# A change to a kernel

A Trainium2 kernel in raw Bass for eight cores. Each change is traced through the code before it is run; then its result is given, and at the end why.

## The inputs

From the reference program:

~~~python
kernel_name = 'mk_adj_preln_d2_adj_512_b2dbd4'
~~~

The reference program's inputs, by name, type and shape, before any split over the cores:

~~~text
x: float32 [64, 256, 512]
adj: float32 [256, 256]
L0_gnn_Wq: float32 [512, 512]
L0_gnn_bq: float32 [512]
L0_gnn_Wk: float32 [512, 512]
L0_gnn_bk: float32 [512]
L0_gnn_Wv: float32 [512, 512]
L0_gnn_bv: float32 [512]
L0_gnn_Wo: float32 [512, 512]
L0_gnn_bo: float32 [512]
L1_gnn_weight: float32 [512, 512]
L1_gnn_bias: float32 [512]
~~~

## The kernel

This version passes the check below. Parts that the changes do not touch are left out, as marked.

~~~python
from contextlib import ExitStack
import numpy as np
import concourse.bass as bass
from concourse import mybir
from concourse.bacc import Bacc
from concourse.bass_utils import run_bass_kernel_spmd
F32 = mybir.dt.float32
F32R = mybir.dt.float32r
ALU = mybir.AluOpType
ACT = mybir.ActivationFunctionType
P = 128
EPS = 1e-5
MASK = 1e9
HUGE = 3.0e38
def adjacency_layers(nc, x, adj, Wq, bq, Wk, bk, Wv, bv, Wo, bo, W1, b1, out):
    NB, N, D = x.shape
    H = 8
    HD = D // H
    NT = N // P
    DC = D // P
    PAIRS = H // 2
    LAST = NB * PAIRS - 1
    RING = 5
    SCALE = 1.0 / HD ** 0.5
    WARM, KEEP_WARM = 28, 4
    W1_STEP = 6
    assert HD * 2 == P and PAIRS == DC and NT == 2 and N * 2 == D and SCALE == 0.125 and NB >= 6
    FRONT, BACK, ALL_K = range(0, DC // 2), range(DC // 2, DC), range(DC)
    def product_of(g):
        i, c = divmod(g, PAIRS)
        early = {0: ("v0", 0, ALL_K), 1: ("v0", 1, ALL_K), 2: ("v", 1, FRONT), 3: ("v", 1, BACK),
                 4: ("wo", 0, FRONT), 5: ("wo", 0, BACK), 6: ("v", 2, FRONT), 7: ("v", 2, BACK),
                 8: ("wo", 1, FRONT), 9: ("wo", 1, BACK)}
        if g in early:
            return early[g]
        if i == NB - 1 and c >= 1:
            return [("wo", i - 1, FRONT), ("wo", i - 1, BACK), ("w1", i - 2, ALL_K)][c - 1]
        return [("v", i, ALL_K), ("wo", i - 1, ALL_K), ("y", i - 2, range(NT)), ("w1", i - 2, ALL_K)][c]
    def finished_in(g):
        kind, n, chunks = product_of(g)
        return (kind, n) if chunks[-1] == (NT if kind == "y" else DC) - 1 else None
    HALVES_OF_FRONTS = 2 * (sum(3 if n in (0, 1) else 1 for n in range(NB - 2)) + 2)
    BEFORE = {}
# ... lines 44 to 48 left out
    with ExitStack() as ctx:
        def sb(name, shape, dt=F32):
            return ctx.enter_context(nc.sbuf_tensor(name, shape, dt))
        def sem(name):
            return ctx.enter_context(nc.semaphore(name))
        def split_pair(name, shape):
            return sb(name + "_hi", shape, F32R), sb(name + "_lo", shape, F32R)
        wq, wk, wv, wo, w1 = (split_pair(n, [P, DC, D]) for n in ("wq", "wk", "wv", "wo", "w1"))
        adjT = split_pair("adjT", [P, NT, N])
        mask = sb("mask", [P, NT, N])
        obias = sb("obias", [P, D])
        ident = sb("ident", [P, P])
# ... lines 61 to 68 left out
        adjn = xr[:, RING - 1, 0, :].rearrange("p (t m) -> p t m", t=NT)
        h = sb("h", [P, NT, D])
        hT = split_pair("hT", [P, DC, N])
        K_HI, K_LO, Q_HI, Q_LO = range(4)
        qk = sb("qk", [P, 2, 4, N], F32R)
# ... lines 74 to 77 left out
        prob = sb("prob", [P, 2, NT, N])
        total = sb("total", [P, 2 * NT])
        rtotal = sb("rtotal", [P, 2 * NT])
        pT = split_pair("pT", [P, 2, NT, N])
# ... lines 82 to 88 left out
        def bank(name):
            return ctx.enter_context(nc.psum_tensor(name, [P, 512], F32))
        dense = [bank(f"dense{b}") for b in range(4)]
        score = [bank(f"score{e}") for e in range(2)]
        probT = [bank(f"probT{e}") for e in range(2)]
        def banks_of(kind, n):
            if kind in ("ht", "adj") or (kind, n) in (("wo", NB - 1), ("w1", NB - 1)):
                return score
            if kind == "qk":
                return probT if n == 1 else dense[0:2]
            if (kind, n) in (("y", NB - 3), ("w1", NB - 3), ("y", NB - 1)):
                return dense[0:2]
            return dense[2:4]
# ... lines 102 to 105 left out
        adj_loaded, bias_loaded, bo_loaded, b1_loaded = (sem(n) for n in ("adj_loaded", "bias_loaded", "bo_loaded", "b1_loaded"))
        WHOLE = slice(0, DC)
        COLS = [(WHOLE, slice(c * P, (c + 1) * P)) for c in range(PAIRS)]
        CHUNKS = [(slice(c, c + 1), slice(0, D)) for c in range(DC)]
        ROWS = [(slice(0, DC // 2), slice(0, D)), (slice(DC // 2, DC), slice(0, D))]
        x_stage = xr[:, 2:4, :, :].rearrange("p a b d -> p (a b) d")
        WEIGHTS = {
# ... lines 113 to 124 left out
        bias_turned, bias_cols_ready, bias_ready = sem("bias_turned"), sem("bias_cols_ready"), sem("bias_ready")
        def hT_of(n):
            if n != 1:
                return hT
            return tuple(w1[0][:, k * NT:(k + 1) * NT, :].rearrange("p a (b n) -> p (a b) n", n=N) for k in range(2))
        def yT_of(n):
            return hT if n == NB - 2 else yT
        KINDS = ("qk", "v0", "v", "wo", "ht", "adj", "w1", "y")
        filled = {k: sem(f"{k}_filled") for k in KINDS}
        hi_done = {k: sem(f"{k}_hi_done") for k in ("qk", "v0", "v", "ht", "adj", "y")}
        drained = {k: sem(f"{k}_drained") for k in KINDS}
        half_through = {k: sem(f"{k}_half_through") for k in KINDS + ("turn", "attend")}
        score_filled, logit_ready, exp_done = sem("score_filled"), sem("logit_ready"), sem("exp_done")
        rtotal_ready, prob_ready = sem("rtotal_ready"), sem("prob_ready")
        probT_filled, pT_hi_done, pT_ready = sem("probT_filled"), sem("pT_hi_done"), sem("pT_ready")
        attn_filled, orest_ready, omain_ready = sem("attn_filled"), sem("orest_ready"), sem("omain_ready")
        oT_hi_done, oT_ready = sem("oT_hi_done"), sem("oT_ready")
        stats1, mv1_ready, rs1_ready, h_ready, xc_ready = (sem(n) for n in ("stats1", "mv1_ready", "rs1_ready", "h_ready", "xc_ready"))
# ... lines 143 to 145 left out
        def f32(ap):
            return ap.bitcast(F32)
        def flat(ap):
            return ap.rearrange("p a b -> p (a b)")
        def half_of(e):
            return slice(e * HD, (e + 1) * HD)
        block = ctx.enter_context(nc.Block())
        WIDE = {("ht", 0), ("qk", 0), ("qk", 1), ("wo", NB - 1), ("w1", NB - 2), ("y", NB - 1), ("w1", NB - 1)}
        def count_of(n, part):
            return 2 * n + part + 1
        def v_count(i):
            return count_of(i - 1, 1)
        LAST_PIECES = [(0, slice(0, D), score[0][:, :]), (1, slice(0, N), score[1][:, 0:N]), (1, slice(N, D), probT[0][:, 0:N])]
        def filled_count(kind, n, part):
            if kind == "v":
                return v_count(n)
            return count_of(n, part) if (kind, n) in WIDE else count_of(n, 1)
        def chunks_of(part):
            return slice(2 * part, 2 * part + 2)
        @block.sync
        def _(sp):
            def load_x(b):
                sp.dma_start(xr[:, b % RING, :, :], x[b].rearrange("(t p) d -> p t d", p=P)).then_inc(x_loaded[b % RING], 16)
            def load_w(name, k):
                _, source, _, staged, pieces = WEIGHTS[name]
                rows, cols = pieces[k]
                sp.dma_start(staged[:, rows, cols], source.rearrange("(c p) n -> p c n", p=P)[:, rows, cols]).then_inc(w_loaded[name][k], 16)
            sp.dma_start(xr[:, 0, 0, :], x[0, 0:P, :]).then_inc(x0_first_loaded, 16)
            sp.dma_start(xr[:, 0, 1, :], x[0, P:N, :]).then_inc(x_loaded[0], 16)
            load_w("wq", 0)
            load_w("wk", 0)
            for n, b in enumerate((bq, bk, bv)):
                sp.dma_start(bias_rows[n * DC:(n + 1) * DC, :], b.rearrange("(c p) -> c p", p=P)).then_inc(bias_loaded, 16)
            load_w("wq", 1)
            load_w("wk", 1)
            sp.dma_start(adjn[:, :, :], adj.rearrange("(t p) m -> p t m", p=P)).then_inc(adj_loaded, 16)
            load_w("wq", 2)
            load_w("wk", 2)
            load_w("wv", 0)
            load_w("wv", 1)
            load_x(1)
            load_w("wq", 3)
            load_w("wk", 3)
            def load_w_after(name, before):
                for k in range(len(w_lo[before])):
                    sp.wait_ge(w_lo[before][k], 1)
                for k in range(DC):
                    load_w(name, k)
            def store_out(b):
                sp.wait_ge(drained["w1"], b * NT + NT)
                sp.dma_start(out[b].rearrange("(t p) d -> p t d", p=P), xr[:, b % RING, :, :]).then_inc(x_stored[b % RING], 16)
            load_w_after("wo", "wq")
            load_w_after("w1", "wk")
            for k in range(len(w_lo["wv"])):
                sp.wait_ge(w_lo["wv"][k], 1)
            load_x(2)
            load_x(3)
            for g in range(1, LAST):
                i, c = divmod(g, PAIRS)
                if g == 3:
                    sp.wait_ge(mask_ready, 1)
                    sp.wait_ge(filled["adj"], 2)
                    load_x(RING - 1)
                if c == 0 and i >= 3:
                    store_out(i - 3)
                if c == 0 and i >= 3 and i - 3 + RING < NB:
                    sp.wait_ge(x_stored[(i - 3) % RING], ((i - 3) // RING) * 16 + 16)
                    load_x(i - 3 + RING)
            for b in range(NB - 3, NB - 1):
                store_out(b)
            b = NB - 1
            for k, (t, columns, acc) in enumerate(LAST_PIECES):
                sp.wait_ge(drained["w1"], b * NT + k + 1)
                sp.dma_start(out[b, t * P:(t + 1) * P, columns], xr[:, b % RING, t, columns]).then_inc(last_stored, 16)
            for r in range(RING):
                sp.wait_ge(x_stored[r], 16 * len(range(r, NB - 1, RING)))
            sp.wait_ge(last_stored, len(LAST_PIECES) * 16)
# ... lines 223 to 230 left out
            def scales(mv, mv_ready, ve, var_ready, rs, rs_ready, n, tiles):
                own = slice(tiles[0], tiles[-1] + 1)
                pool.wait_ge(mv_ready, n * NT + tiles[-1] + 1)
                pool.tensor_tensor(ve[:, own], mv[:, own, 1], eps[:, own], ALU.add).then_inc(var_ready, len(tiles))
                pool.wait_ge(var_ready, n * NT + tiles[-1] + 1)
                pool.tensor_tensor(rs[:, own], ve[:, own], nhalf[:, own], ALU.pow).then_inc(rs_ready, len(tiles))
            def shifts(mv, rs, rs_ready, nm, nm_ready, n, tiles):
                pool.wait_ge(rs_ready, n * NT + tiles[-1] + 1)
                for t in tiles:
                    pool.tensor_scalar(nm[:, t:t + 1], mv[:, t, 0:1], rs[:, t:t + 1], -1.0, ALU.mult, ALU.mult).then_inc(nm_ready, 1)
            def weight_lo(name, k):
                w, _, _, staged, pieces = WEIGHTS[name]
                rows, cols = pieces[k]
                pool.wait_ge(w_hi[name][k], 1)
                pool.tensor_tensor(w[1][:, rows, cols], staged[:, rows, cols], f32(w[0][:, rows, cols]),
                                   ALU.subtract).then_inc(w_lo[name][k], 1)
            def oT_lo(g):
                pool.wait_ge(oT_hi_done, g + 1)
                c = g % PAIRS
                pool.tensor_tensor(oT[1][:, c, :], omain[:, :], f32(oT[0][:, c, :]), ALU.subtract).then_inc(oT_ready, 1)
            def add_bo(n):
                pool.wait_ge(h_ready, (n + 1) * NT)
                for t in range(NT):
                    pool.tensor_tensor(xr[:, n % RING, t, :], xr[:, n % RING, t, :], obias[:, :], ALU.add).then_inc(xc_ready, 1)
            def add_b1(n):
                pool.wait_ge(z_ready, (n + 1) * NT)
                for t in range(NT):
                    pool.tensor_tensor(xr[:, n % RING, t, :], xr[:, n % RING, t, :], b1bias, ALU.add).then_inc(xb_ready, 1)
            def h2_lo(n):
                pool.wait_ge(h2_hi_done, (n + 1) * NT)
                for t in range(NT):
                    pool.tensor_tensor(h2[1][:, t, :], z[:, t, :], f32(h2[0][:, t, :]), ALU.subtract).then_inc(h2_ready, 1)
# ... lines 263 to 317 left out
        def _(act):
            def weight_hi(name, k):
                w, _, scale, staged, pieces = WEIGHTS[name]
                rows, cols = pieces[k]
                act.wait_ge(w_loaded[name][k], 16)
                act.activation(w[0][:, rows, cols], staged[:, rows, cols], ACT.Copy, scale=scale).then_inc(w_hi[name][k], 1)
            def hi_of(kind, n, part):
                acc = banks_of(kind, n)[part]
                act.wait_ge(filled[kind], filled_count(kind, n, part))
                if kind == "qk":
                    c, ring = n % PAIRS, n % 2
                    if n >= 2:
                        act.wait_ge(score_filled, (n - 1) * 2)
                    bias = bias_cols[:, DC + c:DC + c + 1] if part == 1 else bqs[:, c:c + 1]
                    act.activation(qk[:, ring, K_HI if part == 1 else Q_HI, :], acc[:, 0:N], ACT.Identity,
                                   bias=bias).then_inc(hi_done[kind], 1)
                elif kind == "v0":
                    act.activation(v[:, 0, part, n * PAIRS:(n + 1) * PAIRS, 0, :], acc[:, 0:N].rearrange("p (h d) -> p h d", h=PAIRS),
                                   ACT.Copy).then_inc(hi_done[kind], 1)
                elif kind == "v":
                    act.activation(v[:, n % 2, part, :, 0, :], acc[:, :].rearrange("p (h d) -> p h d", h=H), ACT.Copy).then_inc(hi_done[kind], 1)
                elif kind == "ht":
                    act.activation(flat(hT_of(n)[0][:, chunks_of(part), :]), acc[:, :], ACT.Relu).then_inc(hi_done[kind], 1)
                elif kind == "adj":
                    act.activation(adjT[0][:, part, :], acc[:, 0:N], ACT.Copy).then_inc(hi_done[kind], 1)
                elif kind == "y":
                    act.activation(flat(yT_of(n)[0][:, chunks_of(part), :]), acc[:, :], ACT.Copy).then_inc(hi_done[kind], 1)
            def hi_of_both(kind, n):
                if kind in hi_done:
                    for part in range(2):
                        hi_of(kind, n, part)
            def pT_hi(g):
                act.wait_ge(probT_filled, (g + 1) * 2)
                for e in range(2):
                    act.activation(flat(pT[0][:, e, :, :]), probT[e][:, :], ACT.Copy).then_inc(pT_hi_done, 1)
            def orest_of(g):
                act.wait_ge(attn_filled, (g + 1) * 2)
                for e in range(2):
                    act.activation(orest[half_of(e), :], probT[e][HD:P, 0:N], ACT.Copy).then_inc(orest_ready, 1)
            def oT_hi(g):
                act.wait_ge(omain_ready, (g + 1) * 2)
                act.activation(oT[0][:, g % PAIRS, :], omain[:, :], ACT.Copy).then_inc(oT_hi_done, 1)
            def normalised(n, t):
                act.wait_ge(nm2_ready, n * NT + t + 1)
                act.activation(z[:, t, :], xr[:, n % RING, t, :], ACT.Relu, bias=nm2[:, t:t + 1], scale=rs2[:, t:t + 1]).then_inc(z_ready, 1)
            def h2_hi(n, t):
                act.wait_ge(z_ready, n * NT + t + 1)
                act.activation(h2[0][:, t, :], z[:, t, :], ACT.Relu).then_inc(h2_hi_done, 1)
            act.wait_ge(nm1_ready, 1)
            act.activation(h[:, 0, :], xr[:, 0, 0, :], ACT.Identity, bias=nm1[:, 0:1], scale=rs1[:, 0:1]).then_inc(h_first_ready, 1)
# ... lines 368 to 381 left out
            for g in range(LAST + 1):
# ... lines 383 to 385 left out
                if g >= 2:
                    if c == 2 and i >= 1:
                        if i == NB - 1:
                            act.wait_ge(half_through["wo"], HALVES_OF_FRONTS)
                        else:
                            act.wait_ge(filled["wo"], i * 2)
# ... lines 392 to 441 left out
        def _(dve):
            def lo(out_lo, acc, hi, inc, op0=ALU.add):
                return dve.scalar_tensor_tensor(out=out_lo, in0=acc, scalar=0.0, in1=hi, op0=op0,
                                                op1=ALU.subtract).then_inc(inc, 1)
            def weight_lo(name, k):
                w, _, scale, staged, pieces = WEIGHTS[name]
                rows, cols = pieces[k]
                dve.wait_ge(w_hi[name][k], 1)
                dve.scalar_tensor_tensor(out=w[1][:, rows, cols], in0=staged[:, rows, cols], scalar=scale,
                                         in1=f32(w[0][:, rows, cols]), op0=ALU.mult, op1=ALU.subtract).then_inc(w_lo[name][k], 1)
            def mean_variance(st, stats, mv, mv_ready, n, tiles):
                dve.wait_ge(stats, n * NT + tiles[-1] + 1)
                for t in tiles:
                    dve.bn_aggr(mv[:, t, :], st[:, t, :]).then_inc(mv_ready, 1)
            def statistics1(n):
                dve.wait_ge(x_loaded[n % RING], (n // RING) * 16 + 16)
                for t in range(NT):
                    dve.bn_stats(st1[:, t, :], xr[:, n % RING, t, :]).then_inc(stats1, 1)
            def statistics2(n):
                dve.wait_ge(drained["wo"], (n + 1) * 2)
                dve.wait_ge(z_ready, n * NT)
                for t in range(NT):
                    dve.bn_stats(st2[:, t, :], xr[:, n % RING, t, :]).then_inc(stats2, 1)
            def normalise(dst, src, mv, rs, rs_ready, done, n):
                dve.wait_ge(rs_ready, (n + 1) * NT)
                for t in range(NT):
                    dve.tensor_scalar(dst[:, t, :], src[:, t, :], mv[:, t, 0:1], rs[:, t:t + 1],
                                      ALU.subtract, ALU.mult).then_inc(done, 1)
            def drain(kind, n, part):
                acc = banks_of(kind, n)[part]
                if kind in hi_done:
                    dve.wait_ge(hi_done[kind], count_of(n - 1 if kind == "v" else n, part))
                else:
                    dve.wait_ge(filled[kind], filled_count(kind, n, part))
                if kind == "qk":
                    c, ring = n % PAIRS, n % 2
# ... lines 478 to 482 left out
                    heads = slice(n * PAIRS, (n + 1) * PAIRS)
                    lo(v[:, 0, part, heads, 1, :], acc[:, 0:N].rearrange("p (h d) -> p h d", h=PAIRS),
                       f32(v[:, 0, part, heads, 0, :]), drained[kind])
                elif kind == "v":
                    lo(v[:, n % 2, part, :, 1, :], acc[:, :].rearrange("p (h d) -> p h d", h=H),
                       f32(v[:, n % 2, part, :, 0, :]), drained[kind])
                elif kind == "ht":
                    lo(flat(hT_of(n)[1][:, chunks_of(part), :]), acc[:, :], flat(f32(hT_of(n)[0][:, chunks_of(part), :])), drained[kind], op0=ALU.max)
                elif kind == "adj":
                    lo(adjT[1][:, part, :], acc[:, 0:N], f32(adjT[0][:, part, :]), drained[kind])
                elif kind == "y":
                    lo(flat(yT_of(n)[1][:, chunks_of(part), :]), acc[:, :], flat(f32(yT_of(n)[0][:, chunks_of(part), :])), drained[kind])
                else:
                    dve.wait_ge({"wo": xc_ready, "w1": xb_ready}[kind], count_of(n, part))
                    dve.tensor_tensor(xr[:, n % RING, part, :], acc[:, :], xr[:, n % RING, part, :], ALU.add).then_inc(drained[kind], 1)
            def drain_both(kind, n):
                for part in range(2):
                    drain(kind, n, part)
            def row_sums(g, e):
                dve.wait_ge(exp_done, (g * 2 + e + 1) * NT)
                dve.reciprocal(rtotal[:, e * NT:(e + 1) * NT], total[:, e * NT:(e + 1) * NT]).then_inc(rtotal_ready, 1)
            def pT_lo(g, e):
                dve.wait_ge(pT_hi_done, g * 2 + e + 1)
                lo(flat(pT[1][:, e, :, :]), probT[e][:, :], flat(f32(pT[0][:, e, :, :])), pT_ready)
            def h2_lo(n, t):
                dve.wait_ge(h2_hi_done, n * NT + t + 1)
                lo(h2[1][:, t, :], z[:, t, :], f32(h2[0][:, t, :]), h2_ready, op0=ALU.max)
            def omain_of(g):
                c = g % PAIRS
                dve.wait_ge(orest_ready, (g + 1) * 2)
                if g >= 1:
                    dve.wait_ge(oT_ready, g)
                for e in range(2):
                    own = half_of(e)
                    dve.scalar_tensor_tensor(out=omain[own, :], in0=probT[e][0:HD, 0:N],
                                             scalar=bias_cols[own, 2 * DC + c:2 * DC + c + 1], in1=orest[own, :],
                                             op0=ALU.add, op1=ALU.add).then_inc(omain_ready, 1)
            dve.memset(f32(warm), 0.0).then_inc(warm_ready, 1)
            dve.wait_ge(x0_first_loaded, 16)
# ... lines 522 to 526 left out
            dve.wait_ge(rs1_ready, NT)
            dve.tensor_scalar(h[:, 1, :], xr[:, 0, 1, :], mv1[:, 1, 0:1], rs1[:, 1:2], ALU.subtract, ALU.mult).then_inc(h_ready, NT)
            weight_lo("wq", 0)
            drain("ht", 0, 0)
            drain("ht", 0, 1)
            weight_lo("wk", 0)
            dve.wait_ge(bias_turned, 1)
            dve.tensor_copy(bias_cols[:, :], probT[1][:, 0:3 * DC]).then_inc(bias_cols_ready, 1)
            dve.wait_ge(bias_cols_ready, 1)
            dve.tensor_scalar(bqs[:, :], bias_cols[:, 0:DC], -SCALE, None, ALU.mult).then_inc(bias_ready, 1)
            weight_lo("wq", 1)
            drain("qk", 0, 0)
            weight_lo("wk", 1)
            dve.wait_ge(adj_loaded, 16)
            dve.tensor_scalar(mask[:, :, :], adjn[:, :, :], 1.0, -MASK, ALU.subtract, ALU.mult).then_inc(mask_ready, 1)
            drain("qk", 0, 1)
            weight_lo("wq", 2)
            dve.wait_ge(mask_ready, 1)
            def logits(g, e):
                for t in range(NT):
                    k = e * NT + t
                    dve.tensor_tensor_reduce(
                        out=logit[:, e, t, :], in0=score[e][:, t * N:(t + 1) * N], in1=mask[:, t, :],
                        scale=1.0, scalar=HUGE, op0=ALU.add, op1=ALU.min,
                        accum_out=low[:, k:k + 1]).then_inc(logit_ready, 1)
# ... lines 552 to 622 left out
        def _(pe):
            SPLIT = ((0, 0), (0, 1), (1, 0))
            HIGH, LOW = ((0, 0), (1, 0)), ((0, 1),)
            def cols(k, width=P):
                return slice(k * width, (k + 1) * width)
            halves = dict.fromkeys(half_through, 0)
            def through(mm, kind):
                mm.then_inc(half_through[kind], 1)
                halves[kind] += 1
            def swap(kind):
                pe.wait_ge(half_through[kind], halves[kind])
            def weight_there(name, k):
                pe.wait_ge(w_hi[name][k], 1)
                pe.wait_ge(w_lo[name][k], 1)
            def wide(acc, stationary, moving, chunk, first, last):
                for n, (s, m) in enumerate(SPLIT):
                    mm = pe.matmul(acc, stationary[s][:, chunk[0], chunk[1]], moving[m][:, chunk[0], :],
                                   start=first and n == 0, stop=last and n == 2)
                return mm
            def qk_phase(n, phase, chunks):
                c = n % PAIRS
                accs = banks_of("qk", n)
                if phase == 0 and chunks[0] == 0:
                    if n < len(COLS):
                        weight_there("wq", n)
                        weight_there("wk", n)
                    if c == 0:
                        pe.wait_ge(drained["ht"], count_of(n // PAIRS, 1))
                    pe.wait_ge(drained["qk"], count_of(0 if n == 2 else n - 1, 1))
                if phase == 1 and chunks[0] == 0:
                    swap("qk")
                for k in chunks:
                    for s, m in SPLIT:
                        for side in range(2):
                            own, part = half_of(side), side ^ phase
                            mm = pe.matmul(accs[part][:, 0:N], (wq, wk)[part][s][own, k, cols(c)], hT_of(n // PAIRS)[m][own, k, :],
                                           start=(phase == 0 and k == 0 and (s, m) == SPLIT[0]), stop=(phase == 1 and k == DC - 1 and (s, m) == SPLIT[-1]))
                            if k == DC - 1 and (s, m) == SPLIT[-1]:
                                if phase == 1:
                                    mm.then_inc(filled["qk"], 1)
                                else:
                                    through(mm, "qk")
            def rows_phase(kind, n, phase, chunks, swapped=True):
                accs = banks_of(kind, n)
                front = chunks[0] == 0
                if phase == 0 and front:
                    if (kind, n) == ("y", NB - 3):
                        pe.wait_ge(drained["qk"], count_of(LAST, 1))
                    elif (kind, n) == ("w1", NB - 3):
                        pe.wait_ge(drained["y"], count_of(NB - 3, 1))
                    elif (kind, n) == ("wo", NB - 1):
                        pe.wait_ge(logit_ready, (LAST + 1) * 2 * NT)
                    elif (kind, n) == ("y", NB - 2):
                        pe.wait_ge(drained["wo"], count_of(NB - 2, 1))
                    else:
                        before, m = BEFORE[(kind, n)]
                        pe.wait_ge(drained[before], v_count(m) if before == "v" else count_of(m, 1))
                if kind == "y" and phase == 0:
                    if n == 0:
                        pe.wait_ge(drained["adj"], count_of(0, 1))
                    pe.wait_ge(h2_ready, count_of(n, 1))
                if phase == 1 and swapped or phase == 0 and not front:
                    swap(kind)
                last = phase == 1 and chunks[-1] == (NT if kind == "y" else DC) - 1
                for j in range(2 if kind == "y" else 1):
                    for k in chunks:
                        if phase == 0 and kind == "wo":
                            if n == 0:
                                weight_there("wo", k)
                            pe.wait_ge(oT_ready, n * PAIRS + k + 1)
                        if phase == 0 and kind == "w1":
                            if n == 0:
                                weight_there("w1", k)
                            if k % 2 == 0:
                                pe.wait_ge(drained["y"], count_of(n, k // 2))
                        for s, m in SPLIT:
                            for side in range(2):
                                own, part = half_of(side), side ^ phase
                                closes = k == chunks[-1] and (s, m) == SPLIT[-1] and j == (1 if kind == "y" else 0)
                                begins = phase == 0 and k == 0 and (s, m) == SPLIT[0]
                                if kind == "v":
                                    acc, stationary, moving = accs[part][:, :], hT_of(n)[s][own, k, cols(part)], wv[m][own, k, :]
                                elif kind == "wo":
                                    acc, stationary, moving = accs[part][:, :], oT[s][own, k, cols(part)], wo[m][own, k, :]
                                elif kind == "w1":
                                    acc, stationary, moving = accs[part][:, :], yT_of(n)[s][own, k, cols(part)], w1[m][own, k, :]
                                else:
                                    acc, stationary, moving = accs[part][:, cols(j, N)], h2[s][own, k, cols(2 * part + j)], adjT[m][own, k, :]
                                mm = pe.matmul(acc, stationary, moving, start=begins and j == 0, stop=closes and last, skip_group_check=(kind == "y"))
                                if closes and last:
                                    mm.then_inc(filled[kind], 1)
                                elif closes and (phase == 0 or chunks in (FRONT, BACK[0:1])):
                                    through(mm, kind)
            def v0_phase(half, phase, terms, chunks, begins=False, ends=False):
                accs = banks_of("v0", half)
                for k in chunks:
                    if half == 0 and phase == 0 and k % 2 == 0:
                        pe.wait_ge((w_lo if terms == LOW else w_hi)["wv"][k // 2], 1)
                    for s, m in terms:
                        for side in range(2):
                            own, part = half_of(side), side ^ phase
                            mm = pe.matmul(accs[part][:, 0:N], hT[s][own, k, cols(part)], wv[m][own, k, cols(half, N)],
                                           start=(begins and k == 0 and (s, m) == terms[0]), stop=(ends and k == DC - 1 and (s, m) == terms[-1]))
                            if k == DC - 1 and (s, m) == terms[-1]:
                                if ends:
                                    mm.then_inc(filled["v0"], 1)
                                else:
                                    through(mm, "v0")
            def adj_phase(phase):
                if phase == 0:
                    pe.wait_ge(adj_loaded, 16)
                    pe.wait_ge(logit_ready, 3 * 2 * NT)
                else:
                    swap("adj")
                for t in range(NT):
                    for side in range(2):
                        own, part = half_of(side), side ^ phase
                        mm = pe.transpose(score[part][:, t * P + side * HD:t * P + (side + 1) * HD],
                                          adjn[own, t, cols(part)], ident[own, own])
                        if t == NT - 1:
                            if phase == 1:
                                mm.then_inc(filled["adj"], 1)
                            else:
                                through(mm, "adj")
            def product_phase(g, phase):
                kind, n, chunks = product_of(g)
                if kind == "v0":
                    if phase == 0:
                        pe.wait_ge(drained["v0"], count_of(0, 1))
                    else:
                        swap("v0")
                    return v0_phase(n, phase, HIGH + LOW, chunks, begins=(phase == 0), ends=(phase == 1))
                rows_phase(kind, n, phase, chunks)
            def ht_phase(n, phase):
                if phase == 0:
                    pe.wait_ge(h_ready, (n + 1) * NT)
                    pe.wait_ge(logit_ready, ((n - 1) * PAIRS + 2) * 2 * NT)
                else:
                    swap("ht")
                for j in range(2):
                    for t in range(NT):
                        for side in range(2):
                            own, part = half_of(side), side ^ phase
                            mm = pe.transpose(score[part][:, j * N + t * P + side * HD:j * N + t * P + (side + 1) * HD],
                                              h[own, t, cols(2 * part + j)], ident[own, own])
                            if j == 1 and t == NT - 1:
                                if phase == 1:
                                    mm.then_inc(filled["ht"], 1)
                                else:
                                    through(mm, "ht")
            def turn_phase(g, phase):
                if phase == 0:
                    if g == 0:
                        pe.wait_ge(drained["qk"], count_of(1, 1))
                    else:
                        pe.wait_ge(omain_ready, g * 2)
                    pe.wait_ge(prob_ready, (g + 1) * 2)
                else:
                    swap("turn")
                for t in range(NT):
                    for m in range(NT):
                        for side in range(2):
                            own, e = half_of(side), side ^ phase
                            mm = pe.transpose(probT[e][:, m * N + t * P + side * HD:m * N + t * P + (side + 1) * HD],
                                              prob[own, e, t, cols(m)], ident[own, own])
                            if t == NT - 1 and m == NT - 1:
                                if phase == 1:
                                    mm.then_inc(probT_filled, 1)
                                else:
                                    through(mm, "turn")
            def scores(g):
                pe.wait_ge(drained["qk"], count_of(g, 1))
                if g >= 1:
                    pe.wait_ge(logit_ready, g * 2 * NT)
                if g % PAIRS == 2 and g // PAIRS + 1 < NB:
                    pe.wait_ge(drained["ht"], count_of(g // PAIRS + 1, 1))
                if g == 3:
                    pe.wait_ge(drained["adj"], count_of(0, 1))
                for t in range(NT):
                    for n, (q_part, k_part) in enumerate(((Q_HI, K_HI), (Q_HI, K_LO), (Q_LO, K_HI))):
                        for e in range(2):
                            own = half_of(e)
                            mm = pe.matmul(score[e][:, t * N:(t + 1) * N], qk[own, g % 2, q_part, cols(t)], qk[own, g % 2, k_part, :],
                                           start=(n == 0), stop=(n == 2))
                            if t == NT - 1 and n == 2:
                                mm.then_inc(score_filled, 1)
            def attend_phase(g, phase):
                i, c = divmod(g, PAIRS)
                if phase == 0:
                    if i == 0 and c % 2 == 0:
                        pe.wait_ge(drained["v0"], count_of(c // 2, 1))
                    elif c == 0:
                        pe.wait_ge(drained["v"], v_count(i))
                    pe.wait_ge(pT_ready, (g + 1) * 2)
                else:
                    swap("attend")
                for t in range(NT):
                    for n in range(2):
                        for side in range(2):
                            own, e = half_of(side), side ^ phase
                            mm = pe.matmul(probT[e][:, 0:N], v[own, i % 2, t, 2 * c + e, :, :].rearrange("p a d -> p (a d)"),
                                           pT[n][own, e, t, :], start=(phase == 0 and t == 0 and n == 0), stop=(phase == 1 and t == NT - 1 and n == 1))
                            if t == NT - 1 and n == 1:
                                if phase == 1:
                                    mm.then_inc(attn_filled, 1)
                                else:
                                    through(mm, "attend")
# ... lines 830 to 846 left out
            def second_qk():
                pe.wait_ge(bias_cols_ready, 1)
                for part, w in enumerate((wq, wk)):
                    weight_there(("wq", "wk")[part], 1)
                    for k in range(DC):
                        mm = wide(banks_of("qk", 1)[part][:, 0:N], w, hT, (k, cols(1)), k == 0, k == DC - 1)
                    mm.then_inc(filled["qk"], 1)
            pe.wait_ge(warm_ready, 1)
            for _ in range(WARM):
# ... lines 856 to 858 left out
            for t in range(NT):
                if t == 1:
                    pe.wait_ge(h_ready, NT)
                for part in range(2):
                    for j in range(2):
                        mm = pe.transpose(score[part][:, j * N + t * P:j * N + (t + 1) * P], h[:, t, cols(2 * part + j)], ident[:, :])
                    if t == NT - 1:
                        mm.then_inc(filled["ht"], 1)
            for _ in range(KEEP_WARM):
                pe.matmul(probT[0][:, 0:N], warm[:, 0:P], warm, start=True, stop=True)
# ... lines 869 to 878 left out
            v0_phase(0, 0, LOW, ALL_K)
            qk_phase(2, 1, ALL_K[3:4])
            swap("v0")
            v0_phase(0, 1, LOW, ALL_K, ends=True)
            for g in range(1, LAST - 1):
                i, c = divmod(g, PAIRS)
                turn_phase(g - 1, 0)
                scores(g)
                turn_phase(g - 1, 1)
                qk_phase(g + 2, 0, ALL_K)
                product_phase(g, 0)
                attend_phase(g - 1, 0)
                qk_phase(g + 2, 1, ALL_K[:1])
                attend_phase(g - 1, 1)
                if c == 1 and i + 1 < NB:
                    ht_phase(i + 1, 0)
                if g == 2:
                    adj_phase(0)
                qk_phase(g + 2, 1, ALL_K[1:])
                if c == 1 and i + 1 < NB:
                    ht_phase(i + 1, 1)
                if g == 2:
                    adj_phase(1)
                product_phase(g, 1)
            n = NB - 1
            g = LAST - 1
            turn_phase(g - 1, 0)
            scores(g)
            turn_phase(g - 1, 1)
            rows_phase("y", n - 2, 0, range(NT))
            rows_phase("wo", n - 1, 0, BACK)
            attend_phase(g - 1, 0)
            rows_phase("y", n - 2, 1, range(0, 1))
            attend_phase(g - 1, 1)
            rows_phase("y", n - 2, 1, range(1, NT), swapped=False)
            rows_phase("wo", n - 1, 1, BACK)
            g = LAST
            turn_phase(g - 1, 0)
            scores(g)
            turn_phase(g - 1, 1)
            rows_phase("w1", n - 2, 0, ALL_K)
            attend_phase(g - 1, 0)
            rows_phase("wo", n, 0, FRONT)
            attend_phase(g - 1, 1)
            rows_phase("wo", n, 1, FRONT)
            rows_phase("w1", n - 2, 1, ALL_K[0:1])
            turn_phase(g, 0)
            rows_phase("w1", n - 2, 1, ALL_K[1:2], swapped=False)
            turn_phase(g, 1)
            rows_phase("w1", n - 2, 1, ALL_K[2:3], swapped=False)
            rows_phase("wo", n, 0, BACK[0:1])
            attend_phase(g, 0)
            rows_phase("w1", n - 2, 1, ALL_K[3:4], swapped=False)
            attend_phase(g, 1)
            rows_phase("y", n - 1, 0, range(NT))
            rows_phase("wo", n, 1, BACK[0:1])
            rows_phase("y", n - 1, 1, range(NT))
            def last_w1(n, part, columns, acc):
                for half in (FRONT, BACK):
                    for s, terms in ((0, (0, 1)), (1, (0,))):
                        if part == 0:
                            pe.wait_ge((drained if s else hi_done)["y"], count_of(n, half[0] // 2))
                        for k in half:
                            for m in terms:
                                mm = pe.matmul(acc, yT_of(n)[s][:, k, cols(part)], w1[m][:, k, columns],
                                               start=(k == 0 and (s, m) == (0, 0)), stop=(s == 1 and k == DC - 1))
                mm.then_inc(filled["w1"], 1)
            pe.wait_ge(oT_ready, n * PAIRS + DC)
            for part in range(2):
                wide(score[part][:, :], oT, wo, (DC - 1, cols(part)), False, True).then_inc(filled["wo"], 1)
            for part, acc in enumerate(banks_of("w1", n - 1)):
                pe.wait_ge(drained["y"], count_of(n - 1, part))
                last_w1(n - 1, part, slice(0, D), acc[:, :])
            pe.wait_ge(drained["w1"], count_of(n - 2, 1))
            for t in range(NT):
                pe.wait_ge(h2_ready, count_of(n, t))
                for part in range(2):
                    for j in range(2):
# ... lines 957 to 959 left out
                    if t == NT - 1:
                        mm.then_inc(filled["y"], 1)
            pe.wait_ge(drained["wo"], count_of(n, 1))
            pe.wait_ge(omain_ready, (LAST + 1) * 2)
            for part, columns, acc in LAST_PIECES:
                last_w1(n, part, columns, acc)
CORES = 8
SHARED = ["adj", "L0_gnn_Wq", "L0_gnn_bq", "L0_gnn_Wk", "L0_gnn_bk", "L0_gnn_Wv", "L0_gnn_bv",
          "L0_gnn_Wo", "L0_gnn_bo", "L1_gnn_weight", "L1_gnn_bias"]
def kernel(**inputs):
# ... lines 970 to 974 left out
    args = [nc.dram_tensor("x", x_shape, F32, kind="ExternalInput").ap()]
    args += [nc.dram_tensor(name, a.shape, F32, kind="ExternalInput").ap() for name, a in shared.items()]
    args.append(nc.dram_tensor("out", x_shape, F32, kind="ExternalOutput").ap())
# ... lines 978 to 982 left out
~~~

## The check

Each version is built for the chip and then run in the instruction-level simulator with its race detector on. The run must end, and the outputs must be finite and agree with the reference within bounds. A version can fail by a data race, a semaphore race, a deadlock, NaN or inf, wrong values, a read of memory that it has not written, or a refusal by the build. The simulator fills memory that was never written with NaN and refuses most reads of bytes that still belong to an earlier tile. The race detector takes semaphore waits and drains, with what follows from them, as order. Queue order serves between TensorE's matmuls and transposes, except in the row-tile case below; on another engine it does not order a compute instruction's write after an earlier compute instruction's read, whatever the distance. It also counts as data races, when nothing orders them, two engines on one PSUM bank and 32-partition quadrant, reads included; two matmuls from different row tiles of one tiling mode into one bank and quadrant; and two Pool instructions in which different Q7 cores both read or both write the same 16 partitions, the cores being counted from each operand's start partition. A wait on an engine's compute instruction covers its earlier compute instructions. Most reads of SBUF or PSUM bytes last written under another tensor's name are refused, padding included.

## Change 1, to the kernel above

~~~diff
--- before.py
+++ after.py
@@ -133,7 +133,7 @@
         filled = {k: sem(f"{k}_filled") for k in KINDS}
         hi_done = {k: sem(f"{k}_hi_done") for k in ("qk", "v0", "v", "ht", "adj", "y")}
         drained = {k: sem(f"{k}_drained") for k in KINDS}
-        half_through = {k: sem(f"{k}_half_through") for k in KINDS + ("turn", "attend")}
+        half_through = {k: sem(f"{k}_half_through") for k in KINDS + ("attend",)}
         score_filled, logit_ready, exp_done = sem("score_filled"), sem("logit_ready"), sem("exp_done")
         rtotal_ready, prob_ready = sem("rtotal_ready"), sem("prob_ready")
         probT_filled, pT_hi_done, pT_ready = sem("probT_filled"), sem("pT_hi_done"), sem("pT_ready")
@@ -162,6 +162,12 @@
             return count_of(n, part) if (kind, n) in WIDE else count_of(n, 1)
         def chunks_of(part):
             return slice(2 * part, 2 * part + 2)
+        def tokens_from(tile, side):
+            return tile.rearrange("p k (t r j) -> p k t r j", r=2, j=HD)[:, :, :, side, :]
+        def turned(acc):
+            return acc.rearrange("p (k t j) -> p k t j", t=NT, j=HD)
+        def key_chunks(tile):
+            return tile.rearrange("p e m n -> p (e m) n")
         @block.sync
         def _(sp):
             def load_x(b):
@@ -336,10 +342,12 @@
                                    ACT.Copy).then_inc(hi_done[kind], 1)
                 elif kind == "v":
                     act.activation(v[:, n % 2, part, :, 0, :], acc[:, :].rearrange("p (h d) -> p h d", h=H), ACT.Copy).then_inc(hi_done[kind], 1)
+                elif kind == "ht" and n == 0:
+                    act.activation(flat(hT[0][:, chunks_of(part), :]), acc[:, :], ACT.Relu).then_inc(hi_done[kind], 1)
                 elif kind == "ht":
-                    act.activation(flat(hT_of(n)[0][:, chunks_of(part), :]), acc[:, :], ACT.Relu).then_inc(hi_done[kind], 1)
+                    act.activation(tokens_from(hT_of(n)[0], part), turned(acc[:, :]), ACT.Relu).then_inc(hi_done[kind], 1)
                 elif kind == "adj":
-                    act.activation(adjT[0][:, part, :], acc[:, 0:N], ACT.Copy).then_inc(hi_done[kind], 1)
+                    act.activation(tokens_from(adjT[0], part), turned(acc[:, 0:N]), ACT.Copy).then_inc(hi_done[kind], 1)
                 elif kind == "y":
                     act.activation(flat(yT_of(n)[0][:, chunks_of(part), :]), acc[:, :], ACT.Copy).then_inc(hi_done[kind], 1)
             def hi_of_both(kind, n):
@@ -348,8 +356,8 @@
                         hi_of(kind, n, part)
             def pT_hi(g):
                 act.wait_ge(probT_filled, (g + 1) * 2)
-                for e in range(2):
-                    act.activation(flat(pT[0][:, e, :, :]), probT[e][:, :], ACT.Copy).then_inc(pT_hi_done, 1)
+                for side in range(2):
+                    act.activation(tokens_from(key_chunks(pT[0]), side), turned(probT[side][:, :]), ACT.Copy).then_inc(pT_hi_done, 1)
             def orest_of(g):
                 act.wait_ge(attn_filled, (g + 1) * 2)
                 for e in range(2):
@@ -486,10 +494,12 @@
                 elif kind == "v":
                     lo(v[:, n % 2, part, :, 1, :], acc[:, :].rearrange("p (h d) -> p h d", h=H),
                        f32(v[:, n % 2, part, :, 0, :]), drained[kind])
+                elif kind == "ht" and n == 0:
+                    lo(flat(hT[1][:, chunks_of(part), :]), acc[:, :], flat(f32(hT[0][:, chunks_of(part), :])), drained[kind], op0=ALU.max)
                 elif kind == "ht":
-                    lo(flat(hT_of(n)[1][:, chunks_of(part), :]), acc[:, :], flat(f32(hT_of(n)[0][:, chunks_of(part), :])), drained[kind], op0=ALU.max)
+                    lo(tokens_from(hT_of(n)[1], part), turned(acc[:, :]), f32(tokens_from(hT_of(n)[0], part)), drained[kind], op0=ALU.max)
                 elif kind == "adj":
-                    lo(adjT[1][:, part, :], acc[:, 0:N], f32(adjT[0][:, part, :]), drained[kind])
+                    lo(tokens_from(adjT[1], part), turned(acc[:, 0:N]), f32(tokens_from(adjT[0], part)), drained[kind])
                 elif kind == "y":
                     lo(flat(yT_of(n)[1][:, chunks_of(part), :]), acc[:, :], flat(f32(yT_of(n)[0][:, chunks_of(part), :])), drained[kind])
                 else:
@@ -501,9 +511,9 @@
             def row_sums(g, e):
                 dve.wait_ge(exp_done, (g * 2 + e + 1) * NT)
                 dve.reciprocal(rtotal[:, e * NT:(e + 1) * NT], total[:, e * NT:(e + 1) * NT]).then_inc(rtotal_ready, 1)
-            def pT_lo(g, e):
-                dve.wait_ge(pT_hi_done, g * 2 + e + 1)
-                lo(flat(pT[1][:, e, :, :]), probT[e][:, :], flat(f32(pT[0][:, e, :, :])), pT_ready)
+            def pT_lo(g, side):
+                dve.wait_ge(pT_hi_done, g * 2 + side + 1)
+                lo(tokens_from(key_chunks(pT[1]), side), turned(probT[side][:, :]), f32(tokens_from(key_chunks(pT[0]), side)), pT_ready)
             def h2_lo(n, t):
                 dve.wait_ge(h2_hi_done, n * NT + t + 1)
                 lo(h2[1][:, t, :], z[:, t, :], f32(h2[0][:, t, :]), h2_ready, op0=ALU.max)
@@ -728,22 +738,16 @@
                                     mm.then_inc(filled["v0"], 1)
                                 else:
                                     through(mm, "v0")
-            def adj_phase(phase):
-                if phase == 0:
-                    pe.wait_ge(adj_loaded, 16)
-                    pe.wait_ge(logit_ready, 3 * 2 * NT)
-                else:
-                    swap("adj")
-                for t in range(NT):
-                    for side in range(2):
-                        own, part = half_of(side), side ^ phase
-                        mm = pe.transpose(score[part][:, t * P + side * HD:t * P + (side + 1) * HD],
-                                          adjn[own, t, cols(part)], ident[own, own])
-                        if t == NT - 1:
-                            if phase == 1:
+            def turn_adj():
+                pe.wait_ge(adj_loaded, 16)
+                pe.wait_ge(logit_ready, 3 * 2 * NT)
+                for m in range(NT):
+                    for t in range(NT):
+                        for side in range(2):
+                            own = half_of(side)
+                            mm = pe.transpose(score[side][:, m * P + t * HD:m * P + (t + 1) * HD], adjn[own, t, cols(m)], ident[own, own])
+                            if m == NT - 1 and t == NT - 1:
                                 mm.then_inc(filled["adj"], 1)
-                            else:
-                                through(mm, "adj")
             def product_phase(g, phase):
                 kind, n, chunks = product_of(g)
                 if kind == "v0":
@@ -753,43 +757,30 @@
                         swap("v0")
                     return v0_phase(n, phase, HIGH + LOW, chunks, begins=(phase == 0), ends=(phase == 1))
                 rows_phase(kind, n, phase, chunks)
-            def ht_phase(n, phase):
-                if phase == 0:
-                    pe.wait_ge(h_ready, (n + 1) * NT)
-                    pe.wait_ge(logit_ready, ((n - 1) * PAIRS + 2) * 2 * NT)
-                else:
-                    swap("ht")
-                for j in range(2):
+            def turn_h(n):
+                pe.wait_ge(h_ready, (n + 1) * NT)
+                pe.wait_ge(logit_ready, ((n - 1) * PAIRS + 2) * 2 * NT)
+                for k in ALL_K:
                     for t in range(NT):
                         for side in range(2):
-                            own, part = half_of(side), side ^ phase
-                            mm = pe.transpose(score[part][:, j * N + t * P + side * HD:j * N + t * P + (side + 1) * HD],
-                                              h[own, t, cols(2 * part + j)], ident[own, own])
-                            if j == 1 and t == NT - 1:
-                                if phase == 1:
-                                    mm.then_inc(filled["ht"], 1)
-                                else:
-                                    through(mm, "ht")
-            def turn_phase(g, phase):
-                if phase == 0:
-                    if g == 0:
-                        pe.wait_ge(drained["qk"], count_of(1, 1))
-                    else:
-                        pe.wait_ge(omain_ready, g * 2)
-                    pe.wait_ge(prob_ready, (g + 1) * 2)
+                            own = half_of(side)
+                            mm = pe.transpose(score[side][:, k * P + t * HD:k * P + (t + 1) * HD], h[own, t, cols(k)], ident[own, own])
+                            if k == DC - 1 and t == NT - 1:
+                                mm.then_inc(filled["ht"], 1)
+            def turn(g):
+                if g == 0:
+                    pe.wait_ge(drained["qk"], count_of(1, 1))
                 else:
-                    swap("turn")
-                for t in range(NT):
+                    pe.wait_ge(omain_ready, g * 2)
+                pe.wait_ge(prob_ready, (g + 1) * 2)
+                for e in range(2):
                     for m in range(NT):
-                        for side in range(2):
-                            own, e = half_of(side), side ^ phase
-                            mm = pe.transpose(probT[e][:, m * N + t * P + side * HD:m * N + t * P + (side + 1) * HD],
-                                              prob[own, e, t, cols(m)], ident[own, own])
-                            if t == NT - 1 and m == NT - 1:
-                                if phase == 1:
+                        for t in range(NT):
+                            for side in range(2):
+                                own, k = half_of(side), e * NT + m
+                                mm = pe.transpose(probT[side][:, k * P + t * HD:k * P + (t + 1) * HD], prob[own, e, t, cols(m)], ident[own, own])
+                                if e == 1 and m == NT - 1 and t == NT - 1:
                                     mm.then_inc(probT_filled, 1)
-                                else:
-                                    through(mm, "turn")
             def scores(g):
                 pe.wait_ge(drained["qk"], count_of(g, 1))
                 if g >= 1:
@@ -882,29 +873,23 @@
             v0_phase(0, 1, LOW, ALL_K, ends=True)
             for g in range(1, LAST - 1):
                 i, c = divmod(g, PAIRS)
-                turn_phase(g - 1, 0)
+                turn(g - 1)
                 scores(g)
-                turn_phase(g - 1, 1)
                 qk_phase(g + 2, 0, ALL_K)
                 product_phase(g, 0)
                 attend_phase(g - 1, 0)
                 qk_phase(g + 2, 1, ALL_K[:1])
                 attend_phase(g - 1, 1)
-                if c == 1 and i + 1 < NB:
-                    ht_phase(i + 1, 0)
                 if g == 2:
-                    adj_phase(0)
+                    turn_adj()
                 qk_phase(g + 2, 1, ALL_K[1:])
                 if c == 1 and i + 1 < NB:
-                    ht_phase(i + 1, 1)
-                if g == 2:
-                    adj_phase(1)
+                    turn_h(i + 1)
                 product_phase(g, 1)
             n = NB - 1
             g = LAST - 1
-            turn_phase(g - 1, 0)
+            turn(g - 1)
             scores(g)
-            turn_phase(g - 1, 1)
             rows_phase("y", n - 2, 0, range(NT))
             rows_phase("wo", n - 1, 0, BACK)
             attend_phase(g - 1, 0)
@@ -913,18 +898,16 @@
             rows_phase("y", n - 2, 1, range(1, NT), swapped=False)
             rows_phase("wo", n - 1, 1, BACK)
             g = LAST
-            turn_phase(g - 1, 0)
+            turn(g - 1)
             scores(g)
-            turn_phase(g - 1, 1)
             rows_phase("w1", n - 2, 0, ALL_K)
             attend_phase(g - 1, 0)
             rows_phase("wo", n, 0, FRONT)
             attend_phase(g - 1, 1)
             rows_phase("wo", n, 1, FRONT)
             rows_phase("w1", n - 2, 1, ALL_K[0:1])
-            turn_phase(g, 0)
+            turn(g)
             rows_phase("w1", n - 2, 1, ALL_K[1:2], swapped=False)
-            turn_phase(g, 1)
             rows_phase("w1", n - 2, 1, ALL_K[2:3], swapped=False)
             rows_phase("wo", n, 0, BACK[0:1])
             attend_phase(g, 0)
~~~

### Trace

1. Hunks in order.
 - `half_through` loses the key "turn".
 - New view helpers: `tokens_from`, `turned`, `key_chunks`.
 - ACT `hi_of`: "ht" with n == 0 keeps its old form. Later "ht" and "adj" write strided views of hT, of the w1 overlay or of adjT.
 - ACT `pT_hi` and DVE `pT_lo` go by `side` over pT and probT.
 - DVE `drain` for "ht" and "adj" follows the same views.
 - PE: `adj_phase`, `ht_phase` and `turn_phase` become one-pass `turn_adj`, `turn_h` and `turn`, with no `swap`. They use banks score[0..1] and probT[0..1].
 - PE main loop and tail: the calls are merged. `turn_adj` stands where phase 0 stood and `turn_h` where phase 1 stood.

2. Does the new placement still compute the same transposes? In `turn_h`, `h[own, t, cols(k)]` has 64 token rows and 128 feature columns, so the output is 128 partitions by 64 columns at `k*P + t*HD`. For k=0, t=0 that is columns 0:64; for k=1, t=1, 192:256; for k=3, t=1, 448:512. Bank `side` holds tokens t*128 + side*64 + j of every chunk. `turned(acc)` splits 512 into k=4, t=2, j=64 with strides 128, 64, 1, which is that layout. `tokens_from` splits N=256 into t=2, r=2, j=64 and fixes r=side, so the target is column t*128+side*64+j of chunk k. The old bank held chunk 2*part+j at t*P+side*HD, so hT ends with the same content.

3. The same for pT. `k = e * NT + m`, source `prob[own, e, t, cols(m)]`: keys on the partitions, queries in the columns. `key_chunks` merges adjacent dims e and m of [P, 2, 2, 256] into 4, so chunk k is (e, m). `attend_phase` reads `pT[n][own, e, t, :]` with t as key chunk; it gets the queries in order. For adj, `score[side][:, m*P + t*HD ...]` covers columns 0:256, and `turned(acc[:, 0:N])` gives k=2, t=2, j=64 into adjT [P, 2, 256]. Both layouts agree.

4. Do any readers rely on half a result? Part 0 now means one token half of all chunks rather than two whole chunks. Readers of hT wait `drained["ht"], count_of(n, 1)`, both parts, in `qk_phase` and `scores`. `attend_phase` waits `pT_ready, (g + 1) * 2`. adjT readers wait `drained["adj"], count_of(0, 1)`. w1, a part-wise reader, waits on "y", which is unchanged. `v` of batch n≥1 has no own ht wait, but it follows `scores` at c=2 (g=2 for n=1, g=6 for n=2) on the same queue. That closes.

5. Are two row tiles ever in one bank without a wait? This is what the old `swap` prevented.
 - Within `turn`, row tile `side` writes only probT[side]; in `turn_h` and `turn_adj` only score[side].
 - Entering `turn(g)`: the last PE writer of probT is `attend_phase(g-1, 1)`, where row tile 0 wrote probT[1], so a wait is needed. `pe.wait_ge(omain_ready, g * 2)` comes after orest, which waits `attn_filled, g*2`. For g=0 probT held qk 1, and `drained["qk"], count_of(1, 1)` = 4 covers it.
 - Leaving: `attend_phase(g, 0)` waits pT_ready, reached only after probT_filled; row tile `side` writes probT[side] there anyway.
 - Score: `scores` uses row tile e on score[e], the same pairing as the turns. The tail's "wo" into score waits for all logits first.

6. Did a removed swap order something else? `swap("turn")` also covered earlier PE instructions. The dense banks keep their own waits: `qk_phase` waits on drained["qk"] and has `swap("qk")`; `rows_phase` has its front waits or `swap(kind)`; `v0` has its swap. Phase-1 pieces with `swapped=False` keep the pairing of their first piece, which did swap. So in the tail, w1 pieces 1:2, 2:3 and 3:4 around the single `turn(g)` need nothing from it.

7. Score reuse against DVE. `turn_h(1)` at g=1 waits logit_ready 8, which is logits 0 and 1 at 4 each. `turn_adj` at g=2 waits 12, logits 0 to 2; `scores(2)` before it waited for drained["ht"] = 4, so ht(1) has left score. `scores(3)` waits drained["adj"] = 2. For i=NB-2, `turn_h(NB-1)` waits ((NB-2)*4+2)*4, again through logits of that g. Every wait of the removed blocks is present in the new functions, save the swaps.

8. Fill counts. Each turn increments twice, once per side, on the last transpose of that side. "ht" n≥1 is not in WIDE, so ACT waits 2n+2, both sides. probT_filled waits (g+1)*2; filled["adj"] reaches 2, which also frees `adjn` for `load_x(RING - 1)`. The Trainium skill's TensorE page states that matmuls complete in program order, so the last increment covers both sides.

9. Overwrites. hT is rewritten once filled["ht"] arrives, and `turn_h` follows the whole of `qk_phase(g + 2, 1)`, at g=5 that of qk 7, the last of batch 1. At g=1 `product_phase(1, 1)` still reads hT after `turn_h(1)`; does it clash? `hT_of(1)` lies in w1[0], so no. At g=5 the target hT was last read for batch 0. pT is rewritten after probT_filled of turn(g), which the queue puts behind attend(g-1).

10. PSUM conflict between ACT and DVE: `pT_lo(g, side)` waits `pT_hi_done, g*2+side+1`, so DVE follows ACT into each bank; the drains go by hi_done likewise. No reader starts before both sides are filled.

11. Deadlock? `turn_adj` waits at the place of the old phase 0; `turn_h` waits later than before, at the place where ht was previously finished, so filled["ht"] is not held behind anything new. The extra PE work in `turn` before `scores` has no wait on scores.

12. Legality. Views have three free dims; k and t merge to stride 128, count 8. VectorE takes one PSUM input, the other is SBUF. Outputs are 4-byte. `tile.rearrange` is called on whole tensors such as hT[0]; the `tensor.rearrange` form is a documented one. Parts of drain, first_qk and kernel are left out, so a stale call to a removed name there cannot be excluded; the verdict does not rest on it.

13. Weighing: no fault found. The riskiest access is row tile `side` of `turn(g)` writing probT[side] after attend's crossed phase, closed by `pe.wait_ge(omain_ready, g * 2)`. The forecast is a pass.

Verdict before the run: it passes the check (chance of passing: 88 in 100).

### Result

The version passed the check. It also gave the right result on a Trainium2 chip.

## Why change 1 passed

A near version failed with a data race:

~~~text
RaceCondition: Single-core race (core 0)
WRITE(hT_hi) without proper synchronization with prior op READ(hT_hi) which is PE instruction #1296, but this WRITE is only synchronized with PE instructions through #1291.
Prior Instruction I-3934 :  PE Matmult out=[dt.float32@dense1_set:[[512, 128], [1, 256]]] in=[dt.float32r@hT_hi_set+256:[[1024, 64], [1, 256]], dt.float32r@wk_lo_set+896:[[2048, 64], [1, 128]]] start_tensor_calc=False stop_tensor_calc=False tile_size=(64, 128) tile_position=(0, 0) 
[cut]
~~~

From that version to this one:

~~~diff
--- before.py
+++ after.py
@@ -881,9 +881,9 @@
                 qk_phase(g + 2, 1, ALL_K[:1])
                 attend_phase(g - 1, 1)
-                if c == 1 and i + 1 < NB:
-                    turn_h(i + 1)
                 if g == 2:
                     turn_adj()
                 qk_phase(g + 2, 1, ALL_K[1:])
+                if c == 1 and i + 1 < NB:
+                    turn_h(i + 1)
                 product_phase(g, 1)
             n = NB - 1
~~~

The easiest place to break was the overwrite of hT. `hi_of("ht", n, part)` on ACT waits only for `filled["ht"]`, which the last transposes of `turn_h` raise. That count protects earlier PE readers only, so every matmul reading the old hT must be issued before `turn_h`. Here `turn_h(i + 1)` stands after `qk_phase(g + 2, 1, ALL_K[1:])`.

The near version had it before that line. Its message names a read of `hT_hi_set+256` (chunk 1) with `wk_lo_set+896` (chunk 1, `cols(3)`) into dense1: the `(1, 0)` term, side 0, phase 1 of a c = 3 projection, inside `ALL_K[1:]`. The write was ordered only through #1291. If the ids run consecutively, #1291 is the last transpose and #1296 the fifth matmul of chunk 1, which is that term.

Batch 1 lies in w1[0], so the first trip where reader and writer share hT is g = 9: `qk_phase(11, ...)` reads batch 2 while batch 3 is written. The message does not print the trip or the writer's engine; ACT's hi write is likely.

The rule that a wait on an engine's compute instruction covers its earlier compute instructions comes from the check's text; the message applies it. The Trainium skill's TensorE page states that matmuls complete in program order.

The trace in hindsight. The forecast was right. Step 9 decided it: "`turn_h` follows the whole of `qk_phase(g + 2, 1)`" is the property that the near version lacked. Its worked trips, g = 1 and g = 5, are ones where reader and target differ; the first shared trip, g = 9 with qk 11, was not run by hand. Step 13 ranked the probT row-tile pairing as riskiest instead; its closing wait is real.

Step 12 is false in part: "k and t merge to stride 128, count 8" holds for hT and pT, but adjT has two chunks, so its count is 4. The PSUM views merge wholly, into a run of 512 or 256.

Step 12 also left open stale calls in unprinted lines; the pass settles that.

To carry over. When a two-part PSUM fill becomes one pass, check that each matmul reading the SBUF buffer to be overwritten is issued before the instruction whose increment releases the overwrite, on a trip where reader and writer share that buffer.
